# A change to a kernel

A Trainium2 kernel in raw Bass. Each change is traced through the code before it is run; then its result is given, and at the end why.

## The inputs

From the reference program:

~~~python
kernel_name = 'mk_gnn_resnorm_d1_gnn_r8_f4eb6c'
_drawn_inputs = setup_inputs
def setup_inputs(seed: int=0):
    np.random.seed(seed)
    _w = jnp.asarray
    def _rec_inputs():
        import jax
        import jax.numpy as jnp
        _gk = jax.random.key(seed)
        x = -0.0005121 + 1.001 * jax.random.normal(jax.random.fold_in(_gk, 1), (12500, 64), jnp.float32)
        src = jax.random.randint(jax.random.fold_in(_gk, 2), (200000,), 0, 12500, jnp.int32)
        dst = jnp.minimum((12500 * jax.random.uniform(jax.random.fold_in(_gk, 3), (200000,)) ** 2.0).astype(jnp.int32), 99999)
        _o = jnp.argsort(dst, stable=True)
        src = src[_o]
        dst = dst[_o]
        edge_attr_32 = 0.000216709 + 1.00012 * jax.random.normal(jax.random.fold_in(_gk, 12), (200000, 32), jnp.float32)
        return (x, src, dst, edge_attr_32)
    x, src, dst, edge_attr_32 = _rec_inputs()
    def _L0_gnn_setup():
        import jax, jax.numpy as jnp
        import numpy as np
        N_NODES = 6250
        N_EDGES = 100000
        D_NODE = 64
        D_EDGE = 32
        D_HID = 128
        def _mlp(x, W1, b1, W2, b2):
            return jax.nn.relu(x @ W1 + b1) @ W2 + b2
        key = jax.random.key(seed)
        ks = jax.random.split(key, 12)
        inp = {'nodes': jax.random.normal(ks[0], (N_NODES, D_NODE), dtype=jnp.float32), 'row': jax.random.randint(ks[1], (N_EDGES,), 0, N_NODES, dtype=jnp.int32), 'col': jax.random.randint(ks[2], (N_EDGES,), 0, N_NODES, dtype=jnp.int32), 'edge_features': jax.random.normal(ks[3], (N_EDGES, D_EDGE), dtype=jnp.float32)}
        d_in_msg = 2 * D_NODE + D_EDGE
        inp['mW1'] = jax.random.normal(ks[4], (d_in_msg, D_HID), dtype=jnp.float32) / np.sqrt(d_in_msg)
        inp['mb1'] = jnp.zeros((D_HID,), dtype=jnp.float32)
        inp['mW2'] = jax.random.normal(ks[5], (D_HID, D_NODE), dtype=jnp.float32) / np.sqrt(D_HID)
        inp['mb2'] = jnp.zeros((D_NODE,), dtype=jnp.float32)
        d_in_upd = 2 * D_NODE
        inp['uW1'] = jax.random.normal(ks[6], (d_in_upd, D_HID), dtype=jnp.float32) / np.sqrt(d_in_upd)
        inp['ub1'] = jnp.zeros((D_HID,), dtype=jnp.float32)
        inp['uW2'] = jax.random.normal(ks[7], (D_HID, D_NODE), dtype=jnp.float32) / np.sqrt(D_HID)
        inp['ub2'] = jnp.zeros((D_NODE,), dtype=jnp.float32)
        return inp
    _L0_gnn_all = _L0_gnn_setup()
    _L0_gnn_in = {k: v for k, v in _L0_gnn_all.items() if k in ('mW1', 'mb1', 'mW2', 'mb2', 'uW1', 'ub1', 'uW2', 'ub2')}
    del _L0_gnn_all
    return {'x': x, 'src': src, 'dst': dst, 'edge_attr_32': edge_attr_32, 'L0_gnn_mW1': _L0_gnn_in['mW1'], 'L0_gnn_mb1': _L0_gnn_in['mb1'], 'L0_gnn_mW2': _L0_gnn_in['mW2'], 'L0_gnn_mb2': _L0_gnn_in['mb2'], 'L0_gnn_uW1': _L0_gnn_in['uW1'], 'L0_gnn_ub1': _L0_gnn_in['ub1'], 'L0_gnn_uW2': _L0_gnn_in['uW2'], 'L0_gnn_ub2': _L0_gnn_in['ub2']}
def setup_inputs(seed=0):
    import zlib
    import numpy as np
    out = dict(_drawn_inputs(seed))
    spreads = {'L0_gnn_mb1': (0.0, 0.1),
     'L0_gnn_mb2': (0.0, 0.1),
     'L0_gnn_ub1': (0.0, 0.311),
     'L0_gnn_ub2': (0.0, 0.1)}
    factors = {}
    for name, (base, spread) in spreads.items():
        noise = np.random.default_rng([zlib.crc32(name.encode()), seed]).standard_normal(out[name].shape)
        drawn = base * np.exp(spread * noise) if base else spread * noise
        out[name] = jnp.asarray(drawn.astype(out[name].dtype))
    for name, factor in factors.items():
        out[name] = (out[name] * factor).astype(out[name].dtype)
    return out
~~~

## The kernel

This version passes the check below. Parts that the changes do not touch are left out, as marked.

~~~python
import concourse.bass as bass
from concourse import mybir
from contextlib import ExitStack
N_NODES = 12500
N_EDGES = 200000
D = 64
DE = 32
DH = 128
P = 128
TPG = 4
GE = TPG * P
UNROLL = 8
GROUPS = -(-N_EDGES // (GE * UNROLL)) * UNROLL
ITERS = GROUPS // UNROLL
EDGES = GROUPS * GE
TILES = GROUPS * TPG
GPP = 4
GROWS = GROUPS // GPP
G_END = -(-N_EDGES // GE)
T_END = -(-N_EDGES // P)
WIN = 96
CB = 4
CHUNKS = -(-N_NODES // (P * CB))
CN = CB * P
CW = CB * D
BLOCKS = CHUNKS * CB
NODES = BLOCKS * P
REAL_BLOCKS = N_NODES // P
LAST_BASE = NODES - WIN
RING = 4
TRASH = NODES
AGG_ROWS = NODES + P
AGG_W = DH + 1
TAIL = 2
UPD_LAP = ITERS - CHUNKS + TAIL
TB = 4
TSTEPS = -(-BLOCKS // TB)
OWN_OF = (0, 0, 0, 0, 3, 0, 0, 0)
OWN_TILES = sum(OWN_OF)
OWN = OWN_TILES * P
OWN_N = OWN // UNROLL
OWN_DVE = 20
DVE_AHEAD = 12
ACT_AHEAD = 12
XPARTS = 8
XP = NODES // XPARTS
ASLOTS = UNROLL
BSLOTS = 6
EPS = 1e-5
assert WIN + DE == P and EDGES == TILES * P and GROWS * GPP == GROUPS and CHUNKS % TAIL == 1
assert UPD_LAP % 2 == 0 and ITERS % 2 == 1 and (ITERS - 1) * UNROLL < G_END <= GROUPS and 2 * GPP == UNROLL
def build(nc, x_rows, x_t, src_first, src_all, src_own, dst_groups, dst_tiles, edge_t,
          mw1, mb1, mw2, mb2, uw1, ub1, uw2, ub2, out):
    f32 = mybir.dt.float32
    i32 = mybir.dt.int32
    bf16 = mybir.dt.bfloat16
    u8 = mybir.dt.uint8
    ALU = mybir.AluOpType
    ACT = mybir.ActivationFunctionType
    X = mybir.AxisListType.X
    ds = bass.ds
    ET = mybir.EngineType
    ctx = ExitStack()
    with ctx:
        def sb(name, shape, dt=f32):
            return ctx.enter_context(nc.sbuf_tensor(name, shape, dt))
        def sem(name):
            return ctx.enter_context(nc.semaphore(name))
        def dram(name, shape, dt=f32):
            return nc.dram_tensor(name, shape, dt, kind="Internal").ap()
        src_table = dram("src_table", (NODES, DH))
        dst_table = dram("dst_table", (NODES, DH))
        base_i_dram = dram("window_base_i", (GROUPS,), i32)
        base_f_dram = dram("window_base_f", (GROUPS,))
        spread_dram = dram("window_spread", (GROUPS,))
        lag_dram = dram("window_lag", (GROUPS,))
        own_dram = dram("own_columns", (ITERS + 1, OWN), i32)
        agg_dram = dram("agg_rows", (AGG_ROWS, AGG_W))
        ident = sb("ident", [P, P])
        ident_bf = sb("ident_bf", [P, P], bf16)
        eps = sb("eps", [P, 1])
        iota_i = sb("iota_i", [P, WIN], i32)
        iota = sb("iota", [P, WIN])
        ones_bf = sb("ones_bf", [P, P], bf16)
        w_src = sb("w_src", [P, DH])
        b1_rows = sb("b1_rows", [P, DH])
        w_dst = sb("w_dst", [P, DH])
        w2_pad = sb("w2_pad", [DH, P])
        b2_col = sb("b2_col", [P, 1])
        u1 = sb("u1", [2 * D, DH])
        c1_col = sb("c1_col", [DH, 1])
        u2 = sb("u2", [DH, D])
        c2_rows = sb("c2_rows", [P, D])
        agg_t = sb("agg_t", [DH, NODES])
        xc = sb("xc", [P, NODES])
        resid = sb("resid", [P, BLOCKS * D])
        x_at = nc.lookup_mloc(xc).addr
        src_idx = sb("src_idx", [P, TILES + TPG], i32)
        slot_idx = sb("slot_idx", [P, 2, UNROLL * TPG], i32)
        dst_i = sb("dst_i", [P, TILES], i32)
        rel = sb("rel", [P, TILES])
        base_row = sb("base_row", [1, GROUPS], i32)
        base_lag2 = sb("base_lag2", [1, GROUPS + UNROLL], i32)
        spread_row = sb("spread_row", [1, GROUPS])
        lag_row = sb("lag_row", [1, GROUPS])
        path = sb("path", [1, 2], i32)
        lag_i = sb("lag_i", [GROWS, 1], i32)
        lag_f = sb("lag_f", [GROWS, 1])
        lag = sb("lag", [GROWS, GPP])
        base_mn = sb("base_mn", [GROWS, GPP])
        base_f = sb("base_f", [GROWS, GPP])
        base_i = sb("base_i", [GROWS, GPP], i32)
        dst_mx = sb("dst_mx", [GROWS, GPP])
        spread = sb("spread", [GROWS, GPP])
        ag = sb("ag", [P, UNROLL, TPG * DH])
        picks = sb("picks", [P, RING, GE])
        picked = sb("picked", [P, RING, DH])
        oh = sb("oh", [P, RING, TPG * WIN])
        own_list = sb("own_list", [1, 2, OWN], i32)
        own_x = sb("own_x", [D, 2, OWN])
        hid = sb("hid", [P, 2, TPG * DH])
        dst_g = resid[0:GROWS, 0:GPP * GE].bitcast(i32)
        dst_g_real = resid[0:GROWS, GPP * GE:2 * GPP * GE]
        own_i = resid[0:ITERS + 1, 3 * GPP * GE - OWN:3 * GPP * GE].bitcast(i32)
        base_all = resid[:, 2 * GPP * GE:2 * GPP * GE + GROUPS]
        a_out = [ag[:, n, :] for n in range(ASLOTS)]
        b_out = [picks[:, n, :] for n in range(RING)] + [hid[:, n, :] for n in range(BSLOTS - RING)]
        upd_h = [dst_i[:, v * CN:(v + 1) * CN].bitcast(f32) for v in range(TAIL)]
        upd_sq = [dst_i[:, TAIL * CN + v * CW:][:, 0:CW].bitcast(f32) for v in range(TAIL)]
        banks = [ctx.enter_context(nc.psum_tensor(f"bank{i}", [P, 512], f32)) for i in range(8)]
        ps_h, ps_o, ps_a = banks[0:2], banks[2:4], banks[4:6]
        s_first = sem("s_first")
        s_src = sem("s_src")
        s_dstg = sem("s_dstg")
        s_dstt = sem("s_dstt")
        s_wsrc = sem("s_wsrc")
        s_wdst = sem("s_wdst")
        s_b1 = sem("s_b1")
        s_wedge = sem("s_wedge")
        s_wupd = sem("s_wupd")
        s_resid = sem("s_resid")
        s_xt = [sem(f"s_xt{n}") for n in range(XPARTS)]
        s_const = sem("s_const")
        s_iota = sem("s_iota")
        s_ident = sem("s_ident")
        s_iotaf = sem("s_iotaf")
        s_ident_bf = sem("s_ident_bf")
        s_zero_dve = sem("s_zero_dve")
        s_zero_pool = sem("s_zero_pool")
        s_zero_w = sem("s_zero_w")
        s_zero_act = sem("s_zero_act")
        s_zero_w2 = sem("s_zero_w2")
        s_win = sem("s_win")
        s_base = sem("s_base")
        s_scratch = sem("s_scratch")
        s_back = sem("s_back")
        s_flag = sem("s_flag")
        s_own = sem("s_own")
        s_own_4 = sem("s_own_4")
        s_own_list = sem("s_own_list")
        s_own_dve = sem("s_own_dve")
        s_own_act = sem("s_own_act")
        s_rel = sem("s_rel")
        s_lag = sem("s_lag")
        s_a_mm = sem("s_a_mm")
        s_a_cp = sem("s_a_cp")
        s_a_st = [sem(f"s_a_st{n}") for n in range(ASLOTS)]
        s_b_mm = sem("s_b_mm")
        s_b_cp = sem("s_b_cp")
        s_b_st = [sem(f"s_b_st{n}") for n in range(BSLOTS)]
        s_gathered = [sem(f"s_gathered{i}") for i in range(UNROLL)]
        s_edge = [sem(f"s_edge{i}") for i in range(RING)]
        s_idx = sem("s_idx")
        s_opened = sem("s_opened")
        s_window = [sem(f"s_window{i}") for i in range(RING)]
        s_oh = sem("s_oh")
        s_oht_mm = sem("s_oht_mm")
        s_oht = sem("s_oht")
        s_h = sem("s_h")
        s_pre = sem("s_pre")
        s_relu = sem("s_relu")
        s_agg = sem("s_agg")
        s_added = sem("s_added")
        s_c2 = sem("s_c2")
        s_m1 = sem("s_m1")
        s_u = sem("s_u")
        s_m2 = sem("s_m2")
        s_hu = sem("s_hu")
        s_m3 = sem("s_m3")
        s_sum = sem("s_sum")
        s_summed = sem("s_summed")
        s_mean = sem("s_mean")
        s_red = sem("s_red")
        s_dev = sem("s_dev")
        s_sq = sem("s_sq")
        s_var = sem("s_var")
        s_std = sem("s_std")
        s_rstd = sem("s_rstd")
        s_norm = sem("s_norm")
        s_out = sem("s_out")
        def wait(eng, s, n):
            if not isinstance(n, int) or n > 0:
                eng.wait_ge(s, n)
        def upper_halves(ap):
            return ap.bitcast(bf16).rearrange("p (n two) -> p n two", two=2)[:, :, 1]
        def gathered_of(k, lap):
            return 16 * TPG + lap * 16 * gathered_tiles(k)
        def gathered_tiles(k):
            return TPG - OWN_OF[k]
        def has_own(k, lap):
            return OWN_OF[k] > 0 and not (isinstance(lap, int) and lap == 0)
        def fetch_own_list(sp, lap, par):
            sp.dma_start(own_list[0:1, par, :], own_dram[ds(lap + 1, 1), :]).then_inc(s_own_list, 16)
        def load_own(sp, k, lap, par):
            if k == 5 and not (isinstance(lap, int) and lap == ITERS - 1):
                if not (isinstance(lap, int) and lap == 0):
                    sp.wait_ge(s_own_dve, lap * UNROLL)
                    sp.wait_ge(s_own_act, lap * UNROLL)
                fetch_own_list(sp, lap + 1, 1 - par)
        def own_listed(eng, k, lap):
            if k == 0:
                eng.wait_ge(s_own_list, (lap + 1) * 16)
        def own_places(et, k, lap, par, a, b):
            if a == b or isinstance(lap, int) and lap == ITERS - 1:
                return []
            at = k * OWN_N
            return nc.values_load_multi_w_load_instructions(
                own_list[0:1, par, at + a:at + b], engines=(et,), min_val=x_at, max_val=x_at + 4 * (N_NODES - 1),
                skip_runtime_bounds_check_because="the address of a node's column in xc")[1]
        def own_columns(k, lap, par, a, places, copy, s_done):
            at = k * OWN_N + a
            for n, place in enumerate(places):
                done = copy(own_x[:, 1 - par, at + n:at + n + 1].bitcast(u8),
                            xc[0:D, :].bitcast(u8)[:, ds(place - x_at, 4)])
            if places:
                done.then_inc(s_done, 1)
        def own_columns_dve(k, lap, par, places):
            own_columns(k, lap, par, 0, places, nc.vector.tensor_copy, s_own_dve)
        def own_columns_act(k, lap, par, places):
            def copy(to, of):
                return nc.scalar.activation(to, of, ACT.Copy)
            own_columns(k, lap, par, OWN_DVE, places, copy, s_own_act)
        def gather(pool, g, k, lap, par, tiles=TPG):
            if k == 0 and not (isinstance(lap, int) and lap == 0):
                pool.wait_ge(s_idx, lap * 16)
            wait(pool, s_pre, g - UNROLL + 1)
            pool.sem_inc(s_opened, 1)
            for j in range(tiles):
                c = k * TPG + j
                pool.indirect_dma_start(
                    out=ag[:, k, j * DH:(j + 1) * DH], out_offset=None, in_=src_table,
                    in_offset=bass.IndirectOffsetOnAxis(ap=slot_idx[:, par, c:c + 1], axis=0),
                ).then_inc(s_gathered[k], 16)
        def load_edges(sp, g, k):
            r = k % RING
            wait(sp, s_h, g - RING + 1)
            sp.dma_start(picks[WIN:P, r, :], edge_t[:, ds(g * GE, GE)]).then_inc(s_edge[r], 16)
        def load_window(sp, g, k, base):
            r = k % RING
            wait(sp, s_h, g - RING + 1)
            sp.dma_start(picked[0:WIN, r, :], dst_table[ds(base, WIN), :]).then_inc(s_window[r], 16)
        def transpose_oh(pe, g, k):
            q, r = k % 2, k % RING
            wait(pe, s_oh, g + 1)
            wait(pe, s_oht, g - 1)
            half = upper_halves(oh[:, r, :])
            for j in range(TPG):
                last = nc.tensor.matmul(ps_o[q][0:WIN, j * P:(j + 1) * P], half[:, j * WIN:(j + 1) * WIN],
                                        ident_bf[:, :], start=True, stop=True)
            last.then_inc(s_oht_mm, 1)
        def hidden(pe, g, k, lap, par):
# ... lines 272 to 277 left out
            own = gathered_tiles(k) if has_own(k, lap) else TPG
            before_k = sum(OWN_OF[:k])
            for j in range(TPG):
                last = nc.tensor.matmul(ps_h[q][:, j * DH:(j + 1) * DH], picks[:, r, j * P:(j + 1) * P],
# ... lines 282 to 303 left out
        def copy_oh(g, k):
            act = nc.scalar
            q, r = k % 2, k % RING
            wait(act, s_oht_mm, g + 1)
            wait(act, s_h, g - RING + 1)
            act.activation(picks[0:WIN, r, :], ps_o[q][0:WIN, :], ACT.Copy).then_inc(s_oht, 1)
        def relu(g, k, lap):
            act = nc.scalar
            q = k % 2
            wait(act, s_pre, g + 1)
            if has_own(k, lap):
                at = gathered_tiles(k) * DH
                act.activation(hid[:, q, at:], ps_h[q][:, at:], ACT.Relu)
                act.activation(hid[:, q, 0:at], hid[:, q, 0:at], ACT.Relu).then_inc(s_relu, 1)
                return
            act.activation(hid[:, q, :], hid[:, q, :], ACT.Relu).then_inc(s_relu, 1)
        def one_hot(g, k):
            dve = nc.vector
            r = k % RING
            wait(dve, s_agg, g - RING + 1)
            grid = [P, TPG, WIN]
            dve.tensor_tensor(oh[:, r, :].rearrange("p (j w) -> p j w", w=WIN),
                              iota[:, None, :].to_broadcast(grid),
                              rel[:, ds(g * TPG, TPG)][:, :, None].to_broadcast(grid),
                              ALU.is_equal).then_inc(s_oh, 1)
        def add_source(g, k, lap):
            dve = nc.vector
            q = k % 2
            missing = G_END * TPG - T_END if isinstance(g, int) and g == G_END - 1 else 0
            wait(dve, s_gathered[k], gathered_of(k, lap) - 16 * missing)
            wait(dve, s_h, g + 1)
            wait(dve, s_agg, g - 1)
            w = (gathered_tiles(k) if has_own(k, lap) else TPG) * DH
            dve.tensor_tensor(hid[:, q, 0:w], ps_h[q][:, 0:w], ag[:, k, 0:w], ALU.add).then_inc(s_pre, 1)
        def next_indices(sp, k, lap, par):
            if k != 2 or isinstance(lap, int) and lap == ITERS - 1:
                return
            wait(sp, s_pre, lap * UNROLL)
            w = UNROLL * TPG
            sp.dma_start(slot_idx[:, 1 - par, :], src_all[:, ds((lap + 1) * w, w)]).then_inc(s_idx, 16)
        def add_window(g, k, base):
            dve = nc.vector
            q = k % 2
            wait(dve, s_agg, g + 1)
            wait(dve, s_added, g)
            to, cnt = agg_t[:, ds(base, WIN)], xc[D:P, ds(base, WIN)]
            dve.tensor_tensor(to, ps_a[q][:, 0:WIN], to, ALU.add)
            dve.tensor_tensor(cnt, ps_a[q][D:P, WIN:2 * WIN], cnt, ALU.add).then_inc(s_added, 1)
        def window_bases(eng, start, n):
            row, at = (base_lag2, start + 2) if eng is ET.DVE else (base_row, start)
            return nc.values_load_multi_w_load_instructions(
                row[0:1, ds(at, n)], engines=(eng,), min_val=0, max_val=LAST_BASE,
                skip_runtime_bounds_check_because="the chip clamps them to this range")[1]
        def stored_steps(n, slots):
            return len(range(n, TSTEPS, slots))
        def src_table_stored(eng):
            for n in range(ASLOTS):
                eng.wait_ge(s_a_st[n], stored_steps(n, ASLOTS) * 16)
        def dst_table_stored(eng):
            for n in range(BSLOTS):
                eng.wait_ge(s_b_st[n], stored_steps(n, BSLOTS) * 16)
        def step_blocks(n):
            return min(TB, BLOCKS - n * TB)
        def table_rows(table, n):
            return table[n * TB * P:(n * TB + step_blocks(n)) * P, :].rearrange("(b p) n -> p b n", p=P)
# ... lines 369 to 384 left out
        def act_src_table():
            act = nc.scalar
            for n in range(TSTEPS):
                w = step_blocks(n) * DH
                act.wait_ge(s_a_mm, n + 1)
                wait(act, s_a_st[n % ASLOTS], n // ASLOTS * 16)
                act.activation(a_out[n % ASLOTS][:, 0:w], banks[n % 4][:, 0:w], ACT.Copy).then_inc(s_a_cp, 1)
        def dve_dst_table():
            dve = nc.vector
            dve.wait_ge(s_b1, 16)
            for n in range(TSTEPS):
                nb = step_blocks(n)
                dve.wait_ge(s_b_mm, n + 1)
                wait(dve, s_b_st[n % BSLOTS], n // BSLOTS * 16)
                dve.tensor_tensor(b_out[n % BSLOTS][:, 0:nb * DH].rearrange("p (b n) -> p b n", n=DH),
                                  banks[n % 4][:, 0:nb * DH].rearrange("p (b n) -> p b n", n=DH),
                                  b1_rows[:, None, :].to_broadcast([P, nb, DH]), ALU.add).then_inc(s_b_cp, 1)
        def store_src_table(sp, steps):
            for n in steps:
                sp.wait_ge(s_a_cp, n + 1)
                sp.dma_start(table_rows(src_table, n),
                             a_out[n % ASLOTS][:, 0:step_blocks(n) * DH].rearrange("p (b n) -> p b n", n=DH)
                             ).then_inc(s_a_st[n % ASLOTS], 16)
        def store_dst_table(sp):
            for n in range(TSTEPS):
                sp.wait_ge(s_b_cp, n + 1)
                sp.dma_start(table_rows(dst_table, n),
                             b_out[n % BSLOTS][:, 0:step_blocks(n) * DH].rearrange("p (b n) -> p b n", n=DH)
                             ).then_inc(s_b_st[n % BSLOTS], 16)
# ... lines 414 to 436 left out
        def before(c):
            return c is not None and not (isinstance(c, int) and c == 0)
        def all_chunks(eng, chunk):
            with eng.Fori(0, CHUNKS // TAIL) as n:
                chunk([n * TAIL + v for v in range(TAIL)])
            chunk([CHUNKS - 1])
        def exists(g):
            return not isinstance(g, int) or g < G_END
        def windows_fit(eng, body, other):
            eng.wait_ge(s_flag, 2)
            widest = eng.value_load(path[0:1, 0:1], min_val=0, max_val=NODES)
            with eng.If(widest < WIN):
                body()
            with eng.Else():
                other()
# ... lines 452 to 485 left out
        DVE_STEPS = 4
# ... lines 487 to 543 left out
        def general_scalar():
            act = nc.scalar
            with act.Fori(0, T_END) as t:
                act.wait_ge(t_pre, t * 2 + 2)
                act.activation(g_h[:, 0:DH], g_pre, ACT.Relu).then_inc(t_relu, 1)
# ... lines 549 to 589 left out
        def general_row(dve, t):
            dve.tensor_tensor(g_scr[:, 1:2], trash_f[:, :], g_dcol, ALU.subtract).then_inc(t_row, 1)
            dve.wait_ge(t_row, t * 2 + 1)
            dve.tensor_tensor(g_scr[:, 2:3], g_scr[:, 1:2], g_scr[:, 0:1], ALU.mult).then_inc(t_row, 1)
            dve.wait_ge(t_row, t * 2 + 2)
            dve.tensor_tensor(g_to, g_scr[:, 2:3], g_dcol, ALU.add)
        stat = sb("stat", [P, TAIL, 4 * CB])
        def stats(c, v):
            return [stat[:, v or 0, n * CB:n * CB + filled(c)] for n in range(4)]
        def filled(c):
            return REAL_BLOCKS + 1 - c * CB if isinstance(c, int) and c == CHUNKS - 1 else CB
        def bank_of(v, n):
            return banks[7] if v is None else banks[v * 3 + n]
        def columns_of(t, c):
            return t[:, ds(c * CN, filled(c) * P)]
        def rows_of(c):
            return resid[:, ds(c * CW, filled(c) * D)]
        def blocks(ap):
            return ap.rearrange("p (b d) -> p b d", d=D)
        def pe_m1(c, v=None):
            pe = nc.tensor
            pe.wait_ge(s_c2, c + 1)
            nc.tensor.matmul(bank_of(v, 0)[:, 0:filled(c) * P], w2_pad[:, :], columns_of(agg_t, c),
                             start=True, stop=True).then_inc(s_m1, 1)
        def pe_m2(c, v=None):
            pe = nc.tensor
            pe.wait_ge(s_u, c + 1)
            nc.tensor.matmul(bank_of(v, 1)[:, 0:filled(c) * P], u1[:, :], columns_of(xc, c),
                             start=True, stop=True).then_inc(s_m2, 1)
        def pe_m3(c, v=None):
            pe = nc.tensor
            pe.wait_ge(s_hu, c + 1)
            for b in range(filled(c)):
                last = nc.tensor.matmul(bank_of(v, 2)[:, b * D:(b + 1) * D],
                                        upd_h[v or 0][:, b * P:(b + 1) * P], u2[:, :],
                                        start=True, stop=True)
            last.then_inc(s_m3, 1)
        def dve_c2(c):
            y = blocks(rows_of(c))
            nc.vector.tensor_tensor(y, y, c2_rows[:, None, :].to_broadcast([P, filled(c), D]), ALU.add
                                    ).then_inc(s_c2, 1)
        def dve_stack(c, v=None):
            dve = nc.vector
            dve.wait_ge(s_m1, c + 1)
            cnt = columns_of(xc, c)[D:P, :]
            dve.scalar_tensor_tensor(cnt, cnt, b2_col[D:P, 0:1], bank_of(v, 0)[D:P, 0:filled(c) * P],
                                     ALU.mult, ALU.add).then_inc(s_u, 1)
        def act_relu(c, v=None):
            act = nc.scalar
            act.wait_ge(s_m2, c + 1)
            n = filled(c) * P
            act.activation(upd_h[v or 0][:, 0:n], bank_of(v, 1)[:, 0:n], ACT.Relu, bias=c1_col[:, 0:1]
                           ).then_inc(s_hu, 1)
# ... lines 643 to 656 left out
        def act_square(c, v=None):
            act = nc.scalar
            act.wait_ge(s_dev, c + 1)
            act.activation(upd_sq[v or 0][:, 0:filled(c) * D], rows_of(c), ACT.Square).then_inc(s_sq, 1)
        def dve_variance(c, v=None):
            dve = nc.vector
            dve.wait_ge(s_sq, c + 1)
            dve.reduce_sum(stats(c, v)[2], blocks(upd_sq[v or 0][:, 0:filled(c) * D]), X).then_inc(s_var, 1)
        def act_deviation(c, v=None):
            act = nc.scalar
            act.wait_ge(s_var, c + 1)
            act.activation(stats(c, v)[3], stats(c, v)[2], ACT.Sqrt, bias=eps[:, 0:1], scale=1.0 / D
                           ).then_inc(s_std, 1)
        def dve_normalize(c, v=None):
            dve = nc.vector
            y = blocks(rows_of(c))
            rstd, _, _, std = stats(c, v)
            dve.wait_ge(s_std, c + 1)
            dve.reciprocal(rstd, std).then_inc(s_rstd, 1)
            dve.wait_ge(s_rstd, c + 1)
            dve.tensor_tensor(y, y, rstd[:, :, None].to_broadcast([P, filled(c), D]), ALU.mult
                              ).then_inc(s_norm, 1)
        def act_store(c):
            act = nc.scalar
            act.wait_ge(s_norm, c + 1)
            if isinstance(c, int) and c == CHUNKS - 1:
                whole, rest = divmod(N_NODES - c * CN, P)
                act.dma_start(out[c * CN + whole * P:, :],
                              rows_of(c)[0:rest, whole * D:(whole + 1) * D]).then_inc(s_out, 16)
            else:
                whole = CB
            act.dma_start(out[ds(c * CN, whole * P), :].rearrange("(b p) d -> p b d", p=P),
                          blocks(rows_of(c))[:, 0:whole, :]).then_inc(s_out, 16)
        def each(stage, cs):
            for v, c in enumerate(cs):
                stage(c, v)
        def pe_chunks(cs):
            each(pe_m1, cs)
            each(pe_m2, cs)
            each(pe_m3, cs)
        def act_chunks(cs):
            each(act_relu, cs)
            each(act_square, cs)
            each(act_deviation, cs)
            for c in cs:
                act_store(c)
        def dve_chunks(cs):
            for c in cs:
                dve_c2(c)
            each(dve_stack, cs)
            each(dve_center, cs)
            each(dve_variance, cs)
            each(dve_normalize, cs)
# ... lines 710 to 728 left out
            def windowed():
                for k in range(UNROLL):
                    gather(pool, UNROLL + k, k, 1, 1, gathered_tiles(k))
                with pool.Fori(1, (ITERS - 1) // 2) as i:
                    for par in range(2):
                        for k in range(UNROLL):
                            lap = i * 2 + par
                            gather(pool, lap * UNROLL + k, k, lap, par, gathered_tiles(k))
                for g in range((ITERS - 1) * UNROLL, G_END):
                    gather(pool, g, g % UNROLL, ITERS - 1, 0, min(gathered_tiles(g % UNROLL), T_END - g * TPG))
# ... lines 739 to 765 left out
            def load_weights():
                sp.wait_ge(s_zero_w2, 2)
                sp.dma_start(w2_pad[:, D:P], mw2).then_inc(s_wupd, 16)
                sp.dma_start(b2_col[D:P, :], mb2[:, None]).then_inc(s_wupd, 16)
                sp.dma_start(u1[:, :], uw1).then_inc(s_wupd, 16)
                sp.dma_start(c1_col[:, :], ub1[:, None]).then_inc(s_wupd, 16)
                sp.dma_start(u2[:, :], uw2).then_inc(s_wupd, 16)
                sp.dma_start(c2_rows[:, :], ub2[None, :].to_broadcast([P, D])).then_inc(s_wupd, 16)
            def load_x(c):
                if isinstance(c, int) and c == CHUNKS - 1:
                    whole, rest = divmod(N_NODES - c * CN, P)
                    sp.dma_start(resid[0:rest, (c * CB + whole) * D:(c * CB + whole + 1) * D],
                                 x_rows[c * CN + whole * P:, :]).then_inc(s_resid, 16)
                else:
                    whole = CB
                sp.dma_start(blocks(rows_of(c))[:, 0:whole, :],
                             x_rows[ds(c * CN, whole * P), :].rearrange("(b p) d -> p b d", p=P)
                             ).then_inc(s_resid, 16)
# ... lines 784 to 786 left out
                def lap(i, par):
                    bases = window_bases(ET.SP, i * UNROLL, UNROLL)
                    for k in range(UNROLL):
                        g = i * UNROLL + k
                        if exists(g):
                            load_window(sp, g, k, bases[k])
                            load_edges(sp, g, k)
                        next_indices(sp, k, i, par)
                        load_own(sp, k, i, par)
# ... lines 796 to 810 left out
            def general():
                dst_table_stored(sp)
                load_weights()
                with sp.Fori(0, CHUNKS - 1) as c:
                    load_x(c)
                load_x(CHUNKS - 1)
                general_sync()
# ... lines 818 to 828 left out
            def open_update():
                act.wait_ge(s_wupd, 96)
# ... lines 831 to 852 left out
                def finish(c):
                    act_square(c)
                    act_deviation(c)
                    act_store(c)
                laps(act, lap, open_update, finish, act_chunks)
            def general():
                open_update()
                general_scalar()
                all_chunks(act, act_chunks)
# ... lines 862 to 909 left out
            def open_update():
                dve.wait_ge(s_wupd, 96)
                dve.wait_ge(s_resid, (CHUNKS + 1) * 16)
# ... lines 913 to 952 left out
                def finish(c):
                    dve_variance(c)
                    dve_normalize(c)
                laps(dve, lap, open_update, finish, dve_chunks)
            def general():
                open_update()
                general_vector()
                all_chunks(dve, dve_chunks)
# ... lines 961 to 963 left out
            def open_update():
                pe.wait_ge(s_wupd, 96)
            def begin():
                pe.wait_ge(s_ident, 2)
                pe.wait_ge(s_wedge, 16 * RING)
                pe.wait_ge(s_const, 2)
                pe.wait_ge(s_ident_bf, 1)
                pe.wait_ge(s_b_cp, TSTEPS)
# ... lines 972 to 996 left out
                def finish(c):
                    pass
                laps(pe, lap, open_update, finish, pe_chunks)
            def general():
                begin()
                open_update()
                general_tensor()
                all_chunks(pe, pe_chunks)
            windows_fit(pe, windowed, general)
def kernel(x, src, dst, edge_attr_32, L0_gnn_mW1, L0_gnn_mb1, L0_gnn_mW2, L0_gnn_mb2,
# ... lines 1007 to 1017 left out
    arrays = {
# ... lines 1019 to 1022 left out
        "src_own": np.concatenate([np.concatenate(
            [src_p.reshape(ITERS, UNROLL, TPG, P)[:, k, TPG - OWN_OF[k]:, :].reshape(ITERS, OWN_OF[k] * P)
             for k in range(UNROLL)], axis=1), np.zeros((1, OWN), src_p.dtype)]),
        "dst_groups": dst_p.reshape(GROWS, GPP * GE),
# ... lines 1027 to 1034 left out
    args = [nc.dram_tensor(name, a.shape, mybir.dt.from_np(a.dtype), kind="ExternalInput").ap()
            for name, a in arrays.items()]
    out = nc.dram_tensor("out", (N_NODES, D), mybir.dt.float32, kind="ExternalOutput").ap()
# ... lines 1038 to 1040 left out
~~~

## The check

Each version is built for the chip and then run in the instruction-level simulator with its race detector on. The run must end, and the outputs must be finite and agree with the reference within bounds. A version can fail by a data race, a semaphore race, a deadlock, NaN or inf, wrong values, a read of memory that it has not written, or a refusal by the build. The simulator fills memory that was never written with NaN and refuses most reads of bytes that still belong to an earlier tile.

## Change 1, to the kernel above

~~~diff
--- before.py
+++ after.py
@@ -35,7 +35,7 @@
 UPD_LAP = ITERS - CHUNKS + TAIL
 TB = 4
 TSTEPS = -(-BLOCKS // TB)
-OWN_OF = (0, 0, 0, 0, 3, 0, 0, 0)
+OWN_OF = (0, 0, 1, 0, 1, 0, 1, 0)
 OWN_TILES = sum(OWN_OF)
 OWN = OWN_TILES * P
 OWN_N = OWN // UNROLL
~~~

### Trace

1. The one hunk changes `OWN_OF` from `(0,0,0,0,3,0,0,0)` to `(0,0,1,0,1,0,1,0)`. It feeds `gathered_tiles`, `gathered_of`, `has_own`, the split in `relu` and `add_source`, `before_k` in `hidden`, the `src_own` array, and the counts on `s_gathered[2]`, `s_gathered[4]` and `s_gathered[6]`.

2. Sizes. `OWN_TILES` = 1+1+1 = 3 as before, so `OWN` = 384 and `OWN_N` = 48. `own_list`, `own_x`, `own_dram` and `own_i` keep their shapes. With `OWN_DVE` = 20 each step still copies 20 columns on DVE and 28 on ACT. No space changes.

3. Does the host array keep its layout? For each k, the slice `[:, k, TPG - OWN_OF[k]:, :]` gives (49, 0) where `OWN_OF[k]` is 0 and (49, 128) at k = 2, 4, 6. Concatenation gives (49, 384), plus one zero row. The order by k agrees with `before_k = sum(OWN_OF[:k])` = 0, 1, 2. The layout holds.

4. Column split. At k = 2, 4, 6 in laps after 0, `w` in `add_source` is 3*128 = 384, and `relu` takes `at` = 384: ps_h columns 384 to 511 go straight to `hid`, and columns 0 to 383 are rectified in place. The two pieces are disjoint and together cover 512. In `hidden`, `own` = 3. How it uses `own` and where it waits is partly left out, so no conclusion is drawn there.

5. Gather counts in the first laps. In lap 0 each k has four gathers by default (the call itself is left out), matching `gathered_of(k, 0)` = 64. Lap 1 at k = 2 issues `gathered_tiles(2)` = 3, and the wait is 64 + 48 = 112, which is the total. In middle lap 20 at k = 4 the total is 64 + 20*48 = 1024, equal to the wait. The next lap's gather is held by `wait(pool, s_pre, g - UNROLL + 1)`, so it cannot fill an earlier count.

6. Last lap. `GROUPS` = 49*8 = 392 and `ITERS` = 49. `G_END` = ceil(200000/512) = 391 and `T_END` = ceil(200000/128) = 1563. Groups 384 to 390 are gathered, and group 390 has k = 6. Pool issues `min(gathered_tiles(6), T_END - 390*4)` = min(3, 3) = 3 gathers.

7. What does DVE wait for at g = 390? `missing = G_END * TPG - T_END` = 1564 - 1563 = 1, and the wait is `gathered_of(k, lap) - 16 * missing`. At k = 6, lap 48, `gathered_of` = 64 + 48*48 = 2368, so the wait is 2352. After lap 47 the semaphore holds 64 + 47*48 = 2320. The three gathers of lap 48 raise it to 2368, so the wait needs only 32 of 48 increments.

8. Did the old tuple have this shortfall? There `gathered_tiles(6)` was 4, and `gathered_of` = 64 + 48*64 = 3136. Pool issued min(4, 3) = 3, ending at 3120, and the wait was 3136 - 16 = 3120: all of them. The subtraction was for a fourth gather. Now the fourth tile is an own tile, already excluded from `gathered_of`, and it is subtracted twice.

9. Does another wait cover the third gather? `add_source` also waits on `s_h` and `s_agg`. Both come from PE work and say nothing about Pool's gather. It then reads `ag[:, k, 0:w]` with w = 384, including columns 256 to 383, which gather j = 2 writes. All three gathers increment `s_gathered[6]` with nothing between them. The DMA page of the Trainium skill says DMAs are not completed in issue order, and that with two in flight on one semaphore, a later one's engine increments can fill an earlier count. So 2352 can be met by different pairs of gathers, or by mixtures of their partial increments. The subtraction applies when `g` is an int; `missing` exists only for that unrolled last lap.

10. Remaining place: `own_x` is now read at k = 2 and k = 6 too. Columns for a lap are written over all eight steps of the lap before, so k = 2 reads after lap end if PE waits for the full count. The rewrite of a parity starts at k = 0 of the following lap, two steps after the k = 6 read. The deciding order in `hidden` and `lap` is left out; it stays open. `load_own` still refills the list at k = 5 behind counts of `lap * UNROLL`, and eight increments per lap still occur.

11. Weighing: the certain fault is the wait for 2352 out of 2368 at group 390. It is first an ambiguous semaphore wait, and immediately afterwards an unordered read of `ag` against gather j = 2. The wait stands before the read, so a semaphore race is the likelier first report, with a data race as the near alternative. A failure is forecast.

Verdict before the run: it fails with a semaphore race (chance of passing: 5 in 100).

### Result

The version failed with a semaphore race.

~~~text
SemaphoreRace: DVE (I-16048) waits for semaphore $164 s_gathered6 >= 2352, which can be met by Pool (I-633) (incremented it to 2336), Pool (I-636) (incremented it to 2352) and also by Pool (I-636) (incremented it to 2352), Pool (I-639) (incremented it to 2368): on hardware the wait may pass after either.
~~~

## Trying a fix

Steps 7 to 9 found this. The `s_gathered6 >= 2352` in the message is the wait of `add_source` at group 390, and 2336, 2352 and 2368 are Pool's three last-lap gathers. A repair has to count only missing tiles that are not own tiles; `gather` already does.

~~~diff
--- before.py
+++ after.py
@@ -330,5 +330,5 @@
             dve = nc.vector
             q = k % 2
-            missing = G_END * TPG - T_END if isinstance(g, int) and g == G_END - 1 else 0
+            missing = max(0, gathered_tiles(k) - (T_END - g * TPG)) if isinstance(g, int) and g == G_END - 1 else 0
             wait(dve, s_gathered[k], gathered_of(k, lap) - 16 * missing)
             wait(dve, s_h, g + 1)
~~~

At group 390 `missing` becomes max(0, 3 - 3) = 0, so the wait is 2368, exactly what the three gathers reach: neither short nor a deadlock. With the first tuple it would still be 1. No space changes. The risk left is in `hidden` and the engines' `lap` bodies, which are not printed: the order of `own_x` rewrites after the later read at k = 6, and padding in the last own tile. A pass is likelier. Chance of passing: 80 in 100.

The patched version passed the check.

The pass confirms the full wait at group 390 and, in the simulator, that the change then runs with its own tiles at k = 2, 4 and 6; the patched version was not run on a chip. The patch cures the fault: DVE waits for every gather issued there. It gives up no part of the change, only a start of that one add before the last gather landed. The printed lines show no other place to mend. The try called `hidden` and the engines' `lap` bodies not printed; parts of `hidden` and lines of SP's `lap` are printed, and the rest is left out.

## Why change 1 failed

The rule is that DMAs in flight on one semaphore, with nothing that orders them, can fill each other's counts, and only the full count shows that all the data landed. It comes from the message and from the Trainium skill's DMA page. Before the change, the tile without a gather at the last group still counted as a gathered tile, so subtracting it made the wait equal the full total.

A chip could be harmed too: DVE may read `ag[:, 6, 0:384]` before one gather has landed. No chip run shows it.

The trace in hindsight. The forecast of the trace was right, and for the right cause. Steps 6 to 9 decided it. The 3120 of step 8 is not in the message; it follows from the code. Step 4 left the waits in `hidden` open, and step 10's order for `own_x` rested on left-out lines; the patched version keeps the reads at k = 2 and k = 6, and its pass found no fault there. The second fault named in step 11, the unordered read of `ag` for the last gather, is gone in the patched version, where the wait equals the total.

To carry over. When a change moves work between steps of an unrolled lap, recompute the shortened last group: compare the DMAs really issued there with the awaited count, since a correction for a missing tile may be subtracted twice.
